# A change to a kernel

A Trainium2 kernel in raw Bass. Each change is traced through the code before it is run; then its result is given, and at the end why.

## The inputs

From the reference program:

~~~python
kernel_name = 'mk_gnn_preln_d2_gnn_r32_90ce99'
~~~

The reference program's inputs, by name, type and shape:

~~~text
x: float32 [3125, 128]
src: int32 [53125]
dst: int32 [53125]
edge_attr_64: float32 [53125, 64]
edge_weight: float32 [53125]
L0_gnn_W_lin: float32 [128, 128]
L0_gnn_b_lin: float32 [128]
L0_gnn_W_edge: float32 [64, 128]
L0_gnn_b_edge: float32 [128]
L1_gnn_W1: float32 [128, 128]
L1_gnn_b1: float32 [128]
L1_gnn_W2: float32 [128, 128]
L1_gnn_b2: float32 [128]
~~~

## The kernel

This version passes the check below. Parts that the changes do not touch are left out, as marked.

~~~python
from contextlib import ExitStack
import concourse.bass as bass
from concourse import mybir
F32 = mybir.dt.float32
BF16 = mybir.dt.bfloat16
I32 = mybir.dt.int32
ALU = mybir.AluOpType
ACT = mybir.ActivationFunctionType
P = 128
BANK = 512
def build_graph_layers(nc, x, src, dst, edge_attr, edge_weight, W_lin, b_lin, W_edge, b_edge,
                       W1, b1, W2, b2, out):
    N, D = x.shape
    E, DE = edge_attr.shape
    T = -(-N // P)
    NP = T * P
    NR = N - (T - 1) * P
    C = -(-E // P)
    ER = E - (C - 1) * P
    K = 4
    PL = C // K
    LROW = K * P
    LR = E - (PL - 1) * LROW
    DX = DE + 2
    NB = -(-NP // BANK)
    EPS = 1e-5
    assert C % K == 0 and PL <= P and D == P and DX <= P
    TC = T + 1
    REC = DE + 8
    STG = 2
    NSTG = 4
    UNIT = STG * NSTG
    UNITS = C // UNIT
    assert C % UNIT == 0 and T % 2 == 1
    table = nc.dram_tensor("node_table", [NP, D], F32, kind="Internal").ap()
    records = nc.dram_tensor("records", [T * P * TC, REC], F32, kind="Internal").ap()
    wmat = nc.dram_tensor("wmat", [NP, NP], F32, kind="Internal").ap()
    with ExitStack() as ctx:
        def sb(name, shape, dt=F32):
            return ctx.enter_context(nc.sbuf_tensor(name, shape, dt))
        def sem(name):
            return ctx.enter_context(nc.semaphore(name))
        def psum(name, shape, dt=F32):
            return ctx.enter_context(nc.psum_tensor(name, shape, dt))
        x_sb = sb("x_sb", [P, T, D])
        z_sb = sb("z_sb", [P, T, D])
# ... lines 47 to 54 left out
        onehot = arena[:, NP:3 * NP].rearrange("p (k n) -> p k n", k=2)
        arena_b = arena[:, :].bitcast(BF16)
        oh_src = arena_b[:, 0:T * C].rearrange("p (j c) -> p j c", j=T)
        oh_dst = arena_b[:, T * C:2 * T * C]
        rec = sb("rec", [P, 2, TC, REC])
        stage = sb("stage", [P, NSTG, STG, REC])
        metaX = sb("metaX", [P, C, 8])
        metaP = sb("metaP", [P, 3, C])
        edge_acc = sb("edge_acc", [P, T, DX])
        last_row = sb("last_row", [P, D])
        ohd = sb("ohd", [P, 4, P], BF16)
        ohs = sb("ohs", [P, 4, P])
        ohw = sb("ohw", [P, 4, 3, P], BF16)
        hslot = sb("hslot", [P, 4, D])
        iotaF = sb("iotaF", [P, P])
        iotaB = sb("iotaB", [P, P], BF16)
        iotaD = sb("iotaD", [P, P], BF16)
        pcol = sb("pcol", [P, 1])
        ident = sb("ident", [P, P])
        identB = sb("identB", [P, P], BF16)
# ... lines 75 to 78 left out
        ones_col = sb("ones_col", [P, 1])
        listI = sb("listI", [P, 2, LROW + 1], I32)
        listF = sb("listF", [P, 3, LROW])
        ti = sb("ti", [P, 3, C], I32)
        tf = sb("tf", [P, 6, C])
        shiB = sb("shiB", [P, C], BF16)
        tb = sb("tb", [P, C], BF16)
        cumB = sb("cumB", [T, C], BF16)
        before = sb("before", [P, C])
        bad = sb("bad", [P, 4])
        cnt = sb("cnt", [P, 5 * T])
        flagI = sb("flagI", [1, 1], I32)
        slotF = sb("slotF", [P, 2, 3])
        slotI = sb("slotI", [P, 2, 1], I32)
        erow = sb("erow", [P, 2, DX])
# ... lines 94 to 97 left out
        be = sb("be", [P, D])
# ... lines 99 to 110 left out
        acc = psum("acc", [P, 8 * BANK])
        work = [acc[:, (6 + q) * BANK:(7 + q) * BANK] for q in range(2)]
        x_in = sem("x_in")
# ... lines 114 to 116 left out
        pool_consts = sem("pool_consts")
        consts = sem("consts")
# ... lines 119 to 122 left out
        hi_ready = sem("hi_ready")
        oh_src_ready = sem("oh_src_ready")
        oh_dst_ready = sem("oh_dst_ready")
# ... lines 126 to 130 left out
        pairs_copied = sem("pairs_copied")
        count_done = sem("count_done")
        bad_ready = sem("bad_ready")
        bad_done = sem("bad_done")
        flag_ready = sem("flag_ready")
        ln_var = sem("ln_var")
        ln_std = sem("ln_std")
        z_ready = sem("z_ready")
        table_out = sem("table_out")
        gen_consts = sem("gen_consts")
# ... lines 141 to 148 left out
        scattered = [sem(f"scattered{k}") for k in range(NSTG)]
        rec_in = [sem(f"rec_in{k}") for k in range(2)]
        ohd_ready = sem("ohd_ready")
        ohw_ready = sem("ohw_ready")
        built = sem("built")
        evac = sem("evac")
        diag_taken = sem("diag_taken")
        edge_added = sem("edge_added")
# ... lines 157 to 176 left out
        HALF = C // 2
        banks = [(b * BANK, min(NP, (b + 1) * BANK)) for b in range(NB)]
        block = ctx.enter_context(nc.Block())
        def sorted_fits(eng):
            eng.wait_ge(flag_ready, 1)
            return eng.value_load(flagI[0:1, 0:1], min_val=0, max_val=1)
        def build_tiles(eng, body):
            for par in range(2):
                body(0, par)
            with eng.Fori(1, T // 2) as tt:
                for par in range(2):
                    body(tt, par)
            body(T // 2, 0)
        @block.sync
        def _(sp):
# ... lines 192 to 210 left out
            sp.dma_start(we[0:DE, :], W_edge).then_inc(weights_in, 16)
            sp.dma_start(we[DE:DE + 1, :], b_lin.rearrange("(a d) -> a d", a=1)).then_inc(weights_in, 16)
            sp.dma_start(be[DE:DE + 1, :], b_edge.rearrange("(a d) -> a d", a=1)).then_inc(weights_in, 16)
            sp.dma_start(b1s[:, :], b1.rearrange("(a d) -> a d", a=1).broadcast_to([P, D])).then_inc(weights_in, 16)
            sp.dma_start(b2s[:, :], b2.rearrange("(a d) -> a d", a=1).broadcast_to([P, D])).then_inc(weights_in, 16)
            fast = sorted_fits(sp)
            with sp.If(fast):
                def stage_load(unit, k, last=False):
                    row = unit * (UNIT * P) + k * (STG * P)
                    if last:
                        at = (C - STG) * P
                        sp.dma_start(stage[:, k, 0, 0:DE], edge_attr[at:at + P, :]).then_inc(stage_in[k], 16)
                        sp.dma_start(stage[0:ER, k, 1, 0:DE], edge_attr[at + P:E, :]).then_inc(stage_in[k], 16)
                    else:
                        sp.dma_start(stage[:, k, :, 0:DE],
                                     edge_attr[bass.ds(row, STG * P), :].rearrange("(c p) f -> p c f", p=P)).then_inc(stage_in[k], 16)
                    sp.dma_start(stage[:, k, :, DE:REC],
                                 metaX[:, bass.ds(unit * UNIT + k * STG, STG), :]).then_inc(stage_in[k], 16)
                for k in range(NSTG):
                    stage_load(0, k)
                with sp.Fori(0, UNITS - 2) as n:
                    for k in range(NSTG):
                        sp.wait_ge(scattered[k], n * (16 * STG) + 16 * STG)
                        stage_load(n + 1, k)
                for k in range(NSTG):
                    sp.wait_ge(scattered[k], (UNITS - 1) * 16 * STG)
                    stage_load(UNITS - 1, k, last=(k == NSTG - 1))
                for k in range(NSTG):
                    sp.wait_ge(scattered[k], UNITS * 16 * STG)
                for t in range(2):
                    sp.dma_start(rec[:, t, :, :], records[t * P * TC:(t + 1) * P * TC, :]
                                 .rearrange("(p j) r -> p j r", p=P)).then_inc(rec_in[t], 16)
                with sp.Fori(1, T // 2) as tt:
                    for par in range(2):
                        sp.wait_ge(built, tt * (2 * TC) + ((par - 1) * TC + 4))
                        sp.dma_start(rec[:, par, :, :], records[bass.ds(tt * (2 * P * TC) + par * P * TC, P * TC), :]
                                     .rearrange("(p j) r -> p j r", p=P)).then_inc(rec_in[par], 16)
                sp.wait_ge(built, (T - 2) * TC + 4)
                sp.dma_start(rec[:, 0, :, :], records[(T - 1) * P * TC:T * P * TC, :]
                             .rearrange("(p j) r -> p j r", p=P)).then_inc(rec_in[0], 16)
                sp.wait_ge(w_stored, 1)
                sp.wait_ge(sum_done, 1)
                for r in range(2):
                    if r:
                        sp.wait_ge(w_used, T + 4)
                    with sp.Fori(0, T // 4) as q:
                        for k in range(4):
                            sp.wait_ge(w_used, q * 4 + (k + 1 + r * T))
                            sp.dma_start(wslot[:, k, :], wmat[bass.ds(q * (4 * P) + k * P, P), :]).then_inc(w_in[k], 16)
                    sp.wait_ge(w_used, (r + 1) * T)
                    sp.dma_start(wslot[:, 0, :], wmat[(T - 1) * P:T * P, :]).then_inc(w_in[0], 16)
            with sp.Else():
                sp.wait_ge(zeros_out, 16 * T)
                with sp.Fori(0, HALF - 1) as i:
                    for k in range(2):
                        sp.wait_ge(chunk_done, 2 * i + k + 1)
                        sp.dma_start(erow[:, k, 0:DE], edge_attr[bass.ds(i * (2 * P) + k * P, P), :]).then_inc(erow_in[k], 16)
                sp.wait_ge(chunk_done, C - 1)
                sp.dma_start(erow[:, 0, 0:DE], edge_attr[(C - 2) * P:(C - 1) * P, :]).then_inc(erow_in[0], 16)
                sp.wait_ge(chunk_done, C)
                sp.dma_start(erow[0:ER, 1, 0:DE], edge_attr[(C - 1) * P:E, :]).then_inc(erow_in[1], 16)
                for r in range(3):
                    sp.wait_ge(z_ready, r + 1)
                    if r:
                        sp.wait_ge(sum_done, r + 1)
                    sp.dma_start(table.rearrange("(t p) f -> p t f", p=P), z_sb[:, :, :]).then_inc(table_out, 16)
                    sp.wait_ge(table_out, 16 * (r + 1))
            sp.wait_ge(out_ready, 1)
            sp.dma_start(out[0:(T - 1) * P, :].rearrange("(t p) f -> p t f", p=P), z_sb[:, 0:T - 1, :]).then_inc(out_done, 16)
            sp.dma_start(out[(T - 1) * P:N, :], z_sb[0:NR, T - 1, :]).then_inc(out_done, 16)
            sp.wait_ge(out_done, 32)
        @block.gpsimd
        def _(pool):
            pool.memset(listI[:, 0, :], -1).then_inc(pads_set, 1)
            pool.memset(listI[:, 1, :], N - 1).then_inc(pads_set, 1)
            pool.memset(listF[:, 2, :], 0.0).then_inc(pads_set, 1)
            pool.iota(iotaF[:, :], [[1, P]], base=0, channel_multiplier=0,
                      allow_small_or_imprecise_dtypes=True).then_inc(pool_consts, 1)
            pool.iota(pcol[:, :], [[0, 1]], base=0, channel_multiplier=1,
                      allow_small_or_imprecise_dtypes=True).then_inc(pool_consts, 1)
            pool.memset(rec[:, 0, :, :], 0.0).then_inc(pads_set, 1)
            pool.memset(x_sb[:, T - 1, :], 0.0).then_inc(pads_set, 1)
            pool.memset(we[:, :], 0.0).then_inc(pads_set, 1)
            pool.memset(zeros[:, :], 0.0).then_inc(pool_consts, 1)
            pool.memset(ones_col[:, :], 1.0).then_inc(pool_consts, 1)
            pool.memset(metaX[:, :, 0:1], 1.0).then_inc(pool_consts, 1)
            pool.memset(edge_acc[:, :, :], 0.0).then_inc(pool_consts, 1)
            pool.wait_ge(hi_ready, 2)
            for t in range(T):
                last = pool.tensor_scalar(oh_dst.rearrange("p (c t) -> p c t", t=T)[:, :, t], tf[:, 1, :], float(t), None,
                                          ALU.is_equal)
            last.then_inc(oh_dst_ready, 1)
            fast = sorted_fits(pool)
            with pool.If(fast):
                pool.wait_ge(zeros_out, 16 * T)
                def scatter(k, c, n=P):
                    pool.indirect_dma_start(
                        out=records[:, :], out_offset=bass.IndirectOffsetOnAxis(
                            ap=stage[0:n, k, c, REC - 1:REC].bitcast(I32), axis=0),
                        in_=stage[0:n, k, c, :], in_offset=None).then_inc(scattered[k], 16)
                with pool.Fori(0, UNITS - 1) as n:
                    for k in range(NSTG):
# ... lines 313 to 316 left out
                for k in range(NSTG):
                    pool.wait_ge(stage_in[k], UNITS * 32 + (16 if k == NSTG - 1 else 0))
                    for c in range(STG):
                        scatter(k, c, ER if k == NSTG - 1 and c == STG - 1 else P)
            with pool.Else():
                pool.iota(iota_n, [[1, NP]], base=0, channel_multiplier=0,
                          allow_small_or_imprecise_dtypes=True).then_inc(gen_consts, 1)
                pool.memset(erow[:, :, :], 1.0).then_inc(gen_consts, 1)
                for r in range(3):
                    pool.wait_ge(table_out, 16 * (r + 1))
                    with pool.Fori(0, HALF) as i:
                        for k in range(2):
# ... lines 329 to 331 left out
                            pool.indirect_dma_start(
                                out=gath[:, k, :], out_offset=None, in_=table[:, :],
                                in_offset=bass.IndirectOffsetOnAxis(ap=slotI[:, k, :], axis=0)).then_inc(gath_in[k], 16)
        @block.scalar
        def _(act):
            act.wait_ge(ln_var, 1)
            act.activation(std[:, :], std[:, :], ACT.Sqrt).then_inc(ln_std, 1)
            def copy_sums(done, dstT, n):
                act.wait_ge(sum_done, done)
                for lo, hi in banks:
                    act.activation(dstT[0:n, lo:hi], acc[0:n, lo:hi], ACT.Copy).then_inc(sum_copied, 1)
            fast = sorted_fits(act)
            with act.If(fast):
                def weigh(tt, u):
                    s, j = u % 4, u % TC
                    act.wait_ge(ohd_ready, tt * (2 * TC) + u + 1)
                    act.activation(ohw[:, s, 2, :], ohs[:, s, :], ACT.Copy,
                                   scale=rec[:, (u // TC) % 2, j, DE + 4:DE + 5]).then_inc(ohw_ready, 1)
                AHEAD = 2
                def take_last(t):
                    act.wait_ge(last_added, t)
                    act.activation(last_row[:, :], work[0][:, 3 * P:4 * P], ACT.Copy).then_inc(last_taken, 1)
                def store_row(tt, par):
                    act.wait_ge(row_ready, tt * 2 + (par + 1))
                    at = wmat[bass.ds(tt * (2 * P) + par * P, P), :]
                    act.dma_start(at, rows[:, par, 1, :]).then_inc(w_out[par], 16)
                def tile(tt, par):
                    t = tt * 2 + par
                    first = isinstance(tt, int) and tt == 0 and par == 0
                    before_ = (tt, 0) if par else (tt - 1, 1)
                    for j in range(TC):
                        u = par * TC + j
                        if not (isinstance(tt, int) and tt == T // 2 and j + AHEAD >= TC):
                            weigh(tt, u + AHEAD)
                        if j == 0:
                            act.wait_ge(row_summed, t + 1)
                            act.wait_ge(edge_added, t + 1)
                        if j == 1:
                            act.activation(hslot[:, par, :], z_sb[:, bass.ds(t, 1), :].rearrange("p a f -> p (a f)"),
                                           ACT.Copy).then_inc(h_ready, 1)
                        if j == 3 and not first:
                            store_row(*before_)
                        if j == TC - 1:
                            if not first:
                                act.wait_ge(w_out[1 - par], before_[0] * 16 + 16)
                            continue
                        act.wait_ge(built, tt * (2 * TC) + (u + 5))
                        if j == 4 and not first:
                            take_last(tt * 2 + par)
                        act.activation(rows[:, par, :, j * P:(j + 1) * P],
                                       work[j % 2][:, 0:2 * P].rearrange("p (m n) -> p m n", m=2), ACT.Copy)
                        act.activation(edge_row[:, par, j, :], work[j % 2][:, 2 * P:2 * P + DX], ACT.Copy).then_inc(evac, 1)
# ... lines 384 to 414 left out
                    def copy_z(t, k, n):
                        act.wait_ge(w_used, n)
                        act.activation(hslot[:, k, :], z_sb[:, bass.ds(t, 1), :].rearrange("p a f -> p (a f)"),
                                       ACT.Copy).then_inc(h_ready, 1)
# ... lines 419 to 424 left out
        def _(pe):
# ... lines 426 to 428 left out
            for f in range(3):
                for k in range(K):
                    mm = pe.transpose(acc[:, f * BANK + k * PL:f * BANK + (k + 1) * PL],
                                      listF[0:PL, f, k * P:(k + 1) * P], ident[0:PL, 0:PL])
            mm.then_inc(lists_t, 1)
            pe.wait_ge(oh_src_ready, 1)
            tot = acc[0:T, 7 * BANK:7 * BANK + C]
            for j in range(T):
                mm = pe.matmul(tot, pick[:, T - 1 - j:2 * T - 1 - j], oh_src[:, j, :], start=(j == 0), stop=(j == T - 1))
            mm.then_inc(tot_done, 1)
            pe.wait_ge(cum_ready, 1)
            for j in range(T):
# ... lines 441 to 443 left out
                pe.matmul(o, triB[:, :], oh_src[:, j, :], start=True, stop=False)
                pe.matmul(o, spread[:, j, :], cumB[:, :], start=False, stop=True).then_inc(rank_done, 1)
            pe.wait_ge(oh_dst_ready, 1)
            G = 5
            pairs = acc[0:G * T, 5 * BANK:5 * BANK + G * T].rearrange("p (c j) -> p c j", c=G)
            src_by_chunk = oh_src.rearrange("p j c -> p c j")
            pe.matmul(pairs, oh_dst[:, 0:G * T], src_by_chunk[:, 0:G, :], start=True, stop=False, skip_group_check=True)
            with pe.Fori(1, C // G) as q:
                pe.matmul(pairs, oh_dst[:, bass.ds(q * (G * T), G * T)], src_by_chunk[:, bass.ds(q * G, G), :],
                          start=False, stop=False, skip_group_check=True)
            mm = pe.matmul(pairs[0:T, 0, :], oh_dst[:, (C // G) * G * T:C * T], src_by_chunk[:, C - 1, :],
                           start=False, stop=True, skip_group_check=True)
            mm.then_inc(pairs_done, 1)
            pe.wait_ge(pairs_copied, 1)
            for g in range(G):
                mm = pe.matmul(acc[0:T, 4 * BANK:4 * BANK + T], ident[0:G * T, g * T:(g + 1) * T],
                               cnt[0:G * T, g * T:(g + 1) * T], start=(g == 0), stop=(g == G - 1))
            mm.then_inc(count_done, 1)
            pe.wait_ge(bad_ready, 1)
            pe.matmul(acc[0:1, 4 * BANK + 64:4 * BANK + 65], bad[:, 2:3], ones_col[:, :], start=True, stop=True).then_inc(bad_done, 1)
            def clear_sums(n, bs):
                for lo, hi in bs:
                    pe.matmul(acc[0:n, lo:hi], zeros[:, 0:n], zeros[:, 0:hi - lo], start=True, stop=False,
                              skip_group_check=True)
# ... lines 468 to 493 left out
            with pe.If(fast):
# ... lines 495 to 497 left out
                def sum_row(tt, par):
                    t = tt * 2 + par
                    pe.wait_ge(row_ready, t + 1)
                    pe.wait_ge(h_ready, t + 1)
                    for lo, hi in banks[:6]:
                        pe.matmul(acc[:, lo:hi], hslot[:, par, :], rows[:, par, 0, lo:hi], start=False, stop=False,
                                  skip_group_check=True)
                def sum_row_last(par):
                    pe.matmul(work[0][:, 3 * P:4 * P], hslot[:, par, :], rows[:, par, 0, 6 * BANK:NP],
                              start=True, stop=True, skip_group_check=True).then_inc(row_summed, 1)
                def chunk(tt, par, j):
                    u = par * TC + j
                    s, b = u % 4, work[j % 2]
                    pe.wait_ge(ohw_ready, tt * (2 * TC) + (u + 1))
                    if j >= 2:
                        pe.wait_ge(evac, tt * (2 * T) + (par * T + j - 1))
# ... lines 514 to 517 left out
                            pe.wait_ge(diag_taken, tt * 2 + par)
                    if j == 4 and not (isinstance(tt, int) and tt == 0 and par == 0):
                        sum_row_last(1 - par)
                    ohs_b = ohs[:, s, :].bitcast(BF16).rearrange("p (n h) -> p n h", h=2)[:, :, 1]
                    pe.matmul(b[:, 0:P], ohd[:, s, :], ohs_b, start=True, stop=True, skip_group_check=True)
                    for m in range(3):
                        pe.matmul(b[:, P:2 * P], ohd[:, s, :], ohw[:, s, m, :], start=(m == 0),
                                  stop=(m == 2 and j < TC - 1), skip_group_check=True)
                    if j == TC - 1:
                        pe.matmul(b[:, P:2 * P], identB[:, :], identB[:, :], start=False, stop=True, skip_group_check=True)
                    pe.matmul(b[:, 2 * P:2 * P + DX], ohs[:, s, :], rec[:, par, j, 0:DX], start=True, stop=True,
                              skip_group_check=True).then_inc(built, 1)
                def tile(tt, par):
                    for j in range(TC):
                        chunk(tt, par, j)
                        if j == 3 and par:
                            sum_row(tt, 0)
                        elif j == 3 and not (isinstance(tt, int) and tt == 0):
                            sum_row(tt - 1, 1)
# ... lines 537 to 541 left out
                pe.sem_inc(sum_done, 1)
                pe.wait_ge(edge_added, T + 2)
                for g in range(-(-T // 4)):
                    if g == 0:
# ... lines 546 to 571 left out
                        def w_tile(k, w_at, h_at):
                            pe.wait_ge(w_in[k], w_at)
                            pe.wait_ge(h_ready, h_at)
                            for lo, hi in banks:
                                mm = pe.matmul(acc[:, lo:hi], hslot[:, k, :], wslot[:, k, lo:hi], start=False,
                                               stop=False, skip_group_check=True)
                            return mm
# ... lines 579 to 597 left out
        def _(dve):
            chain = [0]
            def link(ins):
                chain[0] += 1
                ins.then_inc(dve_chain, 1)
                dve.wait_ge(dve_chain, chain[0])
            def wide(col):
                return col.unsqueeze(2).broadcast_to([P, T, D])
            def layer_norm_relu(r):
                for t in range(T):
                    last = dve.bn_stats(stats[:, t, :], x_sb[:, t, :])
                link(last)
                for t in range(T):
                    last = dve.bn_aggr(mv[:, t, :], stats[:, t, :])
                link(last)
                dve.tensor_scalar(std[:, :], mv[:, :, 1], EPS, None, ALU.add).then_inc(ln_var, 1)
                dve.wait_ge(ln_std, r + 1)
                link(dve.reciprocal(rstd[:, :], std[:, :]))
                link(dve.tensor_tensor(z_sb[:, :, :], x_sb[:, :, :], wide(mv[:, :, 0]), ALU.subtract))
                link(dve.tensor_tensor(z_sb[:, :, :], z_sb[:, :, :], wide(rstd[:, :]), ALU.mult))
            dve.wait_ge(pool_consts, 2)
            dve.tensor_scalar(ident[:, :], iotaF[:, :], pcol[:, :], None, ALU.is_equal)
            dve.tensor_scalar(identB[:, :], iotaF[:, :], pcol[:, :], None, ALU.is_equal)
            dve.tensor_scalar(triB[:, :], iotaF[:, :], pcol[:, :], None, ALU.is_gt)
            dve.tensor_scalar(pick[:, :], iotaF[:, 0:2 * T - 1], float(T - 1), None, ALU.is_equal)
            dve.tensor_scalar(spread[:, :, :], iotaF[0:T, 0:T].unsqueeze(2).broadcast_to([T, T, P]), pcol[0:T, :], None,
                              ALU.is_equal)
            dve.tensor_scalar(sel[:, :], pcol[:, :], float(DE + 1), None, ALU.is_equal)
            dve.tensor_scalar(iotaD[:, :], iotaF[:, :], 1.0, None, ALU.add)
            dve.tensor_copy(iotaB[:, :], iotaF[:, :]).then_inc(consts, 1)
            dve.wait_ge(lists_in, 16 * 7)
            for f in range(2):
                dve.tensor_copy(listF[:, f, :], listI[:, f, 0:LROW]).then_inc(lists_f, 1)
            dve.wait_ge(lists_t, 1)
            for f in range(3):
# ... lines 633 to 635 left out
            S_HI, D_HI, WR, POS, S_LO, D_LO = range(6)
# ... lines 637 to 639 left out
            dve.tensor_scalar(ti[:, 2, :], ti[:, 0, :], 7, None, ALU.arith_shift_right)
            link(dve.tensor_scalar(listI[:, 0, 0:C], ti[:, 1, :], 7, None, ALU.arith_shift_right))
            dve.tensor_copy(shiB[:, :], ti[:, 2, :])
            dve.tensor_copy(tf[:, S_HI, :], ti[:, 2, :]).then_inc(hi_ready, 1)
            dve.tensor_copy(tf[:, D_HI, :], listI[:, 0, 0:C]).then_inc(hi_ready, 1)
            dve.wait_ge(hi_ready, 2)
            for j in range(T):
                last = dve.tensor_scalar(oh_src[:, j, :], shiB[:, :], float(j), None, ALU.is_equal)
            last.then_inc(oh_src_ready, 1)
            link(dve.memset(before[:, :], 0.0))
            tot = acc[0:T, 7 * BANK:7 * BANK + C]
            dve.wait_ge(tot_done, 1)
            dve.wait_ge(pool_consts, 6)
            link(dve.tensor_copy(tf[0:T, POS, :], tot))
            link(dve.tensor_tensor_scan(tf[0:T, WR, :], ones_col[0:T, :].broadcast_to([T, C]),
# ... lines 655 to 657 left out
            link(dve.tensor_scalar(ti[0:T, 2, :], ti[0:T, 2, :], 255, None, ALU.bitwise_and))
            dve.tensor_copy(cumB[:, :], ti[0:T, 2, :]).then_inc(cum_ready, 1)
            for j in range(T):
                dve.wait_ge(rank_done, j + 1)
                if j:
                    dve.wait_ge(rank_taken, j)
                last = dve.copy_predicated(before[:, :], oh_src[:, j, :].bitcast(mybir.dt.uint16),
                                           acc[:, (j % 4) * BANK:(j % 4) * BANK + C])
                last.then_inc(rank_taken, 1)
            dve.wait_ge(rank_taken, T)
            link(dve.tensor_copy(ti[:, 2, :], before[:, :]))
# ... lines 669 to 679 left out
            link(dve.scalar_tensor_tensor(out=tf[:, WR, :], in0=before[:, :], scalar=1.0 / P, in1=tf[:, WR, :],
                                          op0=ALU.mult, op1=ALU.mult))
            link(dve.tensor_tensor(tf[:, POS, :], tf[:, POS, :], tf[:, WR, :], ALU.add))
            dve.tensor_copy(metaX[:, :, 7].bitcast(I32), tf[:, POS, :])
            dve.tensor_scalar(ti[:, 0, :], ti[:, 0, :], P - 1, None, ALU.bitwise_and)
            link(dve.tensor_scalar(ti[:, 1, :], ti[:, 1, :], P - 1, None, ALU.bitwise_and))
            dve.tensor_scalar(metaX[:, :, 5], ti[:, 1, :], 1.0, None, ALU.add)
            dve.tensor_copy(metaX[:, :, 6], ti[:, 0, :])
            dve.tensor_copy(metaX[:, :, 1], metaP[:, 2, :])
            link(dve.tensor_copy(tb[:, :], metaP[:, 2, :]))
            dve.tensor_copy(metaX[:, :, 2], tb[:, :])
            link(dve.tensor_tensor(tf[:, WR, :], metaP[:, 2, :], tb[:, :], ALU.subtract))
            link(dve.tensor_copy(tb[:, :], tf[:, WR, :]))
            dve.tensor_copy(metaX[:, :, 3], tb[:, :])
            link(dve.tensor_tensor(metaX[:, :, 4], tf[:, WR, :], tb[:, :], ALU.subtract))
            G = 5
            dve.wait_ge(pairs_done, 1)
            dve.tensor_copy(cnt[0:G * T, :], acc[0:G * T, 5 * BANK:5 * BANK + G * T]).then_inc(pairs_copied, 1)
            link(dve.memset(bad[:, :], 0.0))
            link(dve.tensor_tensor(listF[0:PL, 0, 0:LROW - 1], listF[0:PL, 1, 0:LROW - 1], listF[0:PL, 1, 1:LROW], ALU.is_gt))
            link(dve.tensor_reduce(bad[0:PL, 0:1], listF[0:PL, 0, 0:LROW - 1], mybir.AxisListType.X, ALU.add))
            link(dve.tensor_tensor(bad[0:PL - 1, 3:4], listF[0:PL - 1, 1, LROW - 1:LROW], listI[0:PL - 1, 1, LROW:LROW + 1], ALU.is_gt))
            dve.wait_ge(count_done, 1)
            link(dve.scalar_tensor_tensor(out=cnt[0:T, 0:T], in0=ident[0:T, 0:T], scalar=-float(P),
                                          in1=acc[0:T, 4 * BANK:4 * BANK + T], op0=ALU.mult, op1=ALU.add))
            link(dve.tensor_reduce(bad[0:T, 1:2], cnt[0:T, 0:T], mybir.AxisListType.X, ALU.max))
            link(dve.tensor_scalar(bad[0:T, 1:2], bad[0:T, 1:2], -float(P), 0.0, ALU.add, ALU.max))
            link(dve.tensor_tensor(bad[:, 2:3], bad[:, 0:1], bad[:, 1:2], ALU.add))
            dve.tensor_tensor(bad[:, 2:3], bad[:, 2:3], bad[:, 3:4], ALU.add).then_inc(bad_ready, 1)
            dve.wait_ge(bad_done, 1)
            dve.tensor_scalar(flagI[:, :], acc[0:1, 4 * BANK + 64:4 * BANK + 65], 0.0, None, ALU.is_equal).then_inc(flag_ready, 1)
            dve.wait_ge(x_in, 32)
            layer_norm_relu(0)
            dve.tensor_scalar(z_sb[:, :, :], z_sb[:, :, :], 0.0, None, ALU.max).then_inc(z_ready, 1)
            dve.wait_ge(weights_in, 16 * 8)
            dve.tensor_tensor(we[DE:DE + 1, :], we[DE:DE + 1, :], be[DE:DE + 1, :], ALU.add).then_inc(bias_sum, 1)
            def take_slots(n, i, k):
                dve.tensor_copy(slotF[:, k, :], metaP[:, :, bass.ds(2 * i + k, 1)].rearrange("p f a -> p (f a)")).then_inc(ew_ready, 1)
            def one_hot(k):
                dve.tensor_scalar(onehot[:, k, :], iota_n, slotF[:, k, 0:1], None, ALU.is_equal).then_inc(oh_ready, 1)
            def weigh_rows(r):
                with dve.Fori(0, HALF) as i:
                    for k in range(2):
                        n = 2 * i + k + 1
                        dve.wait_ge(chunk_done, n + (r + 1) * C)
                        take_slots(n, i, k)
                        dve.tensor_copy(slotI[:, k, :], metaP[:, 1, bass.ds(2 * i + k, 1)]).then_inc(idx_ready, 1)
                        dve.wait_ge(ew_ready, n + (r + 1) * C)
                        one_hot(k)
                        dve.wait_ge(gath_in[k], i * 16 + 16 + r * HALF * 16)
                        dve.tensor_scalar(msg[:, k, :], gath[:, k, :], ones_col[:, :] if r == 0 else slotF[:, k, 2:3],
                                          None, ALU.mult).then_inc(msg_ready, 1)
            fast = sorted_fits(dve)
            with dve.If(fast):
# ... lines 734 to 736 left out
                def one_hots(tt, u):
                    par, j, s = (u // TC) % 2, u % TC, u % 4
                    r = rec[:, par, j, :]
                    if j == 0:
                        dve.wait_ge(rec_in[par], tt * 16 + (16 + 16 * (u // (2 * TC))))
                    dve.wait_ge(built, tt * (2 * TC) + (u + 1))
                    dve.tensor_scalar(ohd[:, s, :], iotaD[:, :], r[:, DE + 5:DE + 6], None, ALU.is_equal)
                    dve.tensor_scalar(ohs[:, s, :], iotaF[:, :], r[:, DE + 6:DE + 7], None, ALU.is_equal)
                    for m in range(2):
                        last = dve.tensor_scalar(ohw[:, s, m, :], iotaB[:, :], r[:, DE + 6:DE + 7],
                                                 r[:, DE + 2 + m:DE + 3 + m], ALU.is_equal, ALU.mult)
                    last.then_inc(ohd_ready, 1)
                AHEAD = 3
                def tile(tt, par):
                    t = tt * 2 + par
                    for j in range(TC):
                        u = par * TC + j
                        if j == 9 and not (isinstance(tt, int) and tt == 0 and par == 0):
                            add_last(t - 1)
                        if not (isinstance(tt, int) and tt == T // 2 and j + AHEAD >= TC):
                            one_hots(tt, u + AHEAD)
                    u = par * TC + TC - 1
                    b = work[(TC - 1) % 2]
                    dve.wait_ge(built, tt * (2 * TC) + (u + 5))
                    dve.wait_ge(evac, tt * (2 * T) + (par * T + T))
                    dst_ = rows[:, par, :, bass.ds(t * P, P)]
                    dve.tensor_tensor(dst_, dst_, b[:, 0:2 * P].rearrange("p (m n) -> p m n", m=2),
                                      ALU.add).then_inc(row_ready, 1)
                    at = edge_acc[:, bass.ds(t, 1), :].rearrange("p a f -> p (a f)")
                    dve.wait_ge(edge_added, t + 2)
                    dve.tensor_tensor(at, at, b[:, 2 * P:2 * P + DX], ALU.add).then_inc(diag_taken, 1)
                    dve.wait_ge(diag_taken, t + 1)
                    dve.tensor_tensor(edge_acc[:, :, :], edge_acc[:, :, :], edge_row[:, par, :, :],
                                      ALU.add).then_inc(edge_added, 1)
                def add_last(t):
                    dve.wait_ge(last_taken, t + 1)
                    dve.tensor_tensor(sumT[:, 6 * BANK:NP], sumT[:, 6 * BANK:NP], last_row[:, :],
                                      ALU.add).then_inc(last_added, 1)
# ... lines 775 to 818 left out
_INS = ['x', 'src', 'dst', 'edge_attr_64', 'edge_weight', 'L0_gnn_W_lin', 'L0_gnn_b_lin', 'L0_gnn_W_edge',
        'L0_gnn_b_edge', 'L1_gnn_W1', 'L1_gnn_b1', 'L1_gnn_W2', 'L1_gnn_b2']
def kernel(**inputs):
# ... lines 822 to 827 left out
    for name in _INS:
        a = _np.ascontiguousarray(inputs[name])
        arrays[f"in_{name}_dram"] = a
        args.append(nc.dram_tensor(f"in_{name}_dram", a.shape, _mybir.dt.from_np(a.dtype), kind="ExternalInput").ap())
    out = nc.dram_tensor("out_dram", inputs["x"].shape, _mybir.dt.float32, kind="ExternalOutput").ap()
# ... lines 833 to 836 left out
~~~

## The check

Each version is built for the chip and then run in the instruction-level simulator with its race detector on. The run must end, and the outputs must be finite and agree with the reference within bounds. A version can fail by a data race, a semaphore race, a deadlock, NaN or inf, wrong values, a read of memory that it has not written, or a refusal by the build. The simulator fills memory that was never written with NaN and refuses most reads of bytes that still belong to an earlier tile.

## Change 1, to the kernel above

~~~diff
--- before.py
+++ after.py
@@ -26,7 +26,8 @@
     EPS = 1e-5
     assert C % K == 0 and PL <= P and D == P and DX <= P
     TC = T + 1
-    REC = DE + 8
+    MX = 6
+    REC = DE + MX
     STG = 2
     NSTG = 4
     UNIT = STG * NSTG
@@ -55,20 +56,19 @@
         onehot = arena[:, NP:3 * NP].rearrange("p (k n) -> p k n", k=2)
         arena_b = arena[:, :].bitcast(BF16)
         oh_src = arena_b[:, 0:T * C].rearrange("p (j c) -> p j c", j=T)
-        oh_dst = arena_b[:, T * C:2 * T * C]
+        oh_dst = arena_b[:, T * C:2 * T * C].rearrange("p (j c) -> p j c", j=T)
         rec = sb("rec", [P, 2, TC, REC])
         stage = sb("stage", [P, NSTG, STG, REC])
-        metaX = sb("metaX", [P, C, 8])
+        metaX = sb("metaX", [P, C, MX])
         metaP = sb("metaP", [P, 3, C])
         edge_acc = sb("edge_acc", [P, T, DX])
         last_row = sb("last_row", [P, D])
-        ohd = sb("ohd", [P, 4, P], BF16)
+        ohd = sb("ohd", [P, 4, P])
         ohs = sb("ohs", [P, 4, P])
-        ohw = sb("ohw", [P, 4, 3, P], BF16)
+        ohw = sb("ohw", [P, 4, P])
         hslot = sb("hslot", [P, 4, D])
         iotaF = sb("iotaF", [P, P])
-        iotaB = sb("iotaB", [P, P], BF16)
-        iotaD = sb("iotaD", [P, P], BF16)
+        iotaD = sb("iotaD", [P, P])
         pcol = sb("pcol", [P, 1])
         ident = sb("ident", [P, P])
         identB = sb("identB", [P, P], BF16)
@@ -82,11 +82,15 @@
         ti = sb("ti", [P, 3, C], I32)
         tf = sb("tf", [P, 6, C])
         shiB = sb("shiB", [P, C], BF16)
-        tb = sb("tb", [P, C], BF16)
+        dhiB = sb("dhiB", [P, C], BF16)
         cumB = sb("cumB", [T, C], BF16)
         before = sb("before", [P, C])
         bad = sb("bad", [P, 4])
         cnt = sb("cnt", [P, 5 * T])
+        rowsum = sb("rowsum", [T, 1])
+        upto = sb("upto", [T, T])
+        unitF = sb("unitF", [1, T])
+        unitI = sb("unitI", [1, T + 1], I32)
         flagI = sb("flagI", [1, 1], I32)
         slotF = sb("slotF", [P, 2, 3])
         slotI = sb("slotI", [P, 2, 1], I32)
@@ -131,6 +135,8 @@
         pairs_copied = sem("pairs_copied")
         count_done = sem("count_done")
         bad_ready = sem("bad_ready")
+        rowsum_ready = sem("rowsum_ready")
+        cum_done = sem("cum_done")
         bad_done = sem("bad_done")
         flag_ready = sem("flag_ready")
         ln_var = sem("ln_var")
@@ -228,26 +234,32 @@
                                  metaX[:, bass.ds(unit * UNIT + k * STG, STG), :]).then_inc(stage_in[k], 16)
                 for k in range(NSTG):
                     stage_load(0, k)
-                with sp.Fori(0, UNITS - 2) as n:
-                    for k in range(NSTG):
-                        sp.wait_ge(scattered[k], n * (16 * STG) + 16 * STG)
-                        stage_load(n + 1, k)
+                def next_units(first, end):
+                    with sp.If(first < end):
+                        with sp.Fori(first, end) as n:
+                            for k in range(NSTG):
+                                sp.wait_ge(scattered[k], n * (16 * STG) + 16 * STG)
+                                stage_load(n + 1, k)
+                def unit(t):
+                    return sp.value_load(unitI[0:1, bass.ds(t, 1)], min_val=0, max_val=UNITS - 2)
+                def load_records(t, par):
+                    sp.wait_ge(edge_added, t + 1)
+                    sp.dma_start(rec[:, par, :, :], records[bass.ds(t * (P * TC), P * TC), :]
+                                 .rearrange("(p j) r -> p j r", p=P)).then_inc(rec_in[par], 16)
+                with sp.Fori(0, (T - 3) // 2) as tt:
+                    for par in range(2):
+                        next_units(unit(tt * 2 + par), unit(tt * 2 + (par + 1)))
+                        load_records(tt * 2 + par, par)
+                next_units(unit(T - 3), unit(T - 2))
+                load_records(T - 3, (T - 3) % 2)
+                next_units(unit(T - 2), UNITS - 2)
                 for k in range(NSTG):
                     sp.wait_ge(scattered[k], (UNITS - 1) * 16 * STG)
                     stage_load(UNITS - 1, k, last=(k == NSTG - 1))
                 for k in range(NSTG):
                     sp.wait_ge(scattered[k], UNITS * 16 * STG)
-                for t in range(2):
-                    sp.dma_start(rec[:, t, :, :], records[t * P * TC:(t + 1) * P * TC, :]
-                                 .rearrange("(p j) r -> p j r", p=P)).then_inc(rec_in[t], 16)
-                with sp.Fori(1, T // 2) as tt:
-                    for par in range(2):
-                        sp.wait_ge(built, tt * (2 * TC) + ((par - 1) * TC + 4))
-                        sp.dma_start(rec[:, par, :, :], records[bass.ds(tt * (2 * P * TC) + par * P * TC, P * TC), :]
-                                     .rearrange("(p j) r -> p j r", p=P)).then_inc(rec_in[par], 16)
-                sp.wait_ge(built, (T - 2) * TC + 4)
-                sp.dma_start(rec[:, 0, :, :], records[(T - 1) * P * TC:T * P * TC, :]
-                             .rearrange("(p j) r -> p j r", p=P)).then_inc(rec_in[0], 16)
+                for t in (T - 2, T - 1):
+                    load_records(t, t % 2)
                 sp.wait_ge(w_stored, 1)
                 sp.wait_ge(sum_done, 1)
                 for r in range(2):
@@ -261,6 +273,7 @@
                     sp.dma_start(wslot[:, 0, :], wmat[(T - 1) * P:T * P, :]).then_inc(w_in[0], 16)
             with sp.Else():
                 sp.wait_ge(zeros_out, 16 * T)
+                sp.wait_ge(gen_consts, 2)
                 with sp.Fori(0, HALF - 1) as i:
                     for k in range(2):
                         sp.wait_ge(chunk_done, 2 * i + k + 1)
@@ -295,18 +308,13 @@
             pool.memset(ones_col[:, :], 1.0).then_inc(pool_consts, 1)
             pool.memset(metaX[:, :, 0:1], 1.0).then_inc(pool_consts, 1)
             pool.memset(edge_acc[:, :, :], 0.0).then_inc(pool_consts, 1)
-            pool.wait_ge(hi_ready, 2)
-            for t in range(T):
-                last = pool.tensor_scalar(oh_dst.rearrange("p (c t) -> p c t", t=T)[:, :, t], tf[:, 1, :], float(t), None,
-                                          ALU.is_equal)
-            last.then_inc(oh_dst_ready, 1)
             fast = sorted_fits(pool)
             with pool.If(fast):
                 pool.wait_ge(zeros_out, 16 * T)
                 def scatter(k, c, n=P):
                     pool.indirect_dma_start(
                         out=records[:, :], out_offset=bass.IndirectOffsetOnAxis(
-                            ap=stage[0:n, k, c, REC - 1:REC].bitcast(I32), axis=0),
+                            ap=stage[0:n, k, c, DE + 4:DE + 5].bitcast(I32), axis=0),
                         in_=stage[0:n, k, c, :], in_offset=None).then_inc(scattered[k], 16)
                 with pool.Fori(0, UNITS - 1) as n:
                     for k in range(NSTG):
@@ -345,8 +353,8 @@
                 def weigh(tt, u):
                     s, j = u % 4, u % TC
                     act.wait_ge(ohd_ready, tt * (2 * TC) + u + 1)
-                    act.activation(ohw[:, s, 2, :], ohs[:, s, :], ACT.Copy,
-                                   scale=rec[:, (u // TC) % 2, j, DE + 4:DE + 5]).then_inc(ohw_ready, 1)
+                    act.activation(ohw[:, s, :], ohs[:, s, :], ACT.Copy,
+                                   scale=rec[:, (u // TC) % 2, j, DE + 1:DE + 2]).then_inc(ohw_ready, 1)
                 AHEAD = 2
                 def take_last(t):
                     act.wait_ge(last_added, t)
@@ -447,11 +455,12 @@
             G = 5
             pairs = acc[0:G * T, 5 * BANK:5 * BANK + G * T].rearrange("p (c j) -> p c j", c=G)
             src_by_chunk = oh_src.rearrange("p j c -> p c j")
-            pe.matmul(pairs, oh_dst[:, 0:G * T], src_by_chunk[:, 0:G, :], start=True, stop=False, skip_group_check=True)
+            dst_by_chunk = oh_dst.rearrange("p j c -> p c j")
+            pe.matmul(pairs, dst_by_chunk[:, 0:G, :], src_by_chunk[:, 0:G, :], start=True, stop=False, skip_group_check=True)
             with pe.Fori(1, C // G) as q:
-                pe.matmul(pairs, oh_dst[:, bass.ds(q * (G * T), G * T)], src_by_chunk[:, bass.ds(q * G, G), :],
+                pe.matmul(pairs, dst_by_chunk[:, bass.ds(q * G, G), :], src_by_chunk[:, bass.ds(q * G, G), :],
                           start=False, stop=False, skip_group_check=True)
-            mm = pe.matmul(pairs[0:T, 0, :], oh_dst[:, (C // G) * G * T:C * T], src_by_chunk[:, C - 1, :],
+            mm = pe.matmul(pairs[0:T, 0, :], dst_by_chunk[:, C - 1, :], src_by_chunk[:, C - 1, :],
                            start=False, stop=True, skip_group_check=True)
             mm.then_inc(pairs_done, 1)
             pe.wait_ge(pairs_copied, 1)
@@ -459,6 +468,9 @@
                 mm = pe.matmul(acc[0:T, 4 * BANK:4 * BANK + T], ident[0:G * T, g * T:(g + 1) * T],
                                cnt[0:G * T, g * T:(g + 1) * T], start=(g == 0), stop=(g == G - 1))
             mm.then_inc(count_done, 1)
+            pe.wait_ge(rowsum_ready, 1)
+            pe.matmul(acc[0:1, 4 * BANK + 128:4 * BANK + 128 + T], rowsum[:, :], upto[:, :], start=True,
+                      stop=True).then_inc(cum_done, 1)
             pe.wait_ge(bad_ready, 1)
             pe.matmul(acc[0:1, 4 * BANK + 64:4 * BANK + 65], bad[:, 2:3], ones_col[:, :], start=True, stop=True).then_inc(bad_done, 1)
             def clear_sums(n, bs):
@@ -518,11 +530,10 @@
                             pe.wait_ge(diag_taken, tt * 2 + par)
                     if j == 4 and not (isinstance(tt, int) and tt == 0 and par == 0):
                         sum_row_last(1 - par)
-                    ohs_b = ohs[:, s, :].bitcast(BF16).rearrange("p (n h) -> p n h", h=2)[:, :, 1]
-                    pe.matmul(b[:, 0:P], ohd[:, s, :], ohs_b, start=True, stop=True, skip_group_check=True)
-                    for m in range(3):
-                        pe.matmul(b[:, P:2 * P], ohd[:, s, :], ohw[:, s, m, :], start=(m == 0),
-                                  stop=(m == 2 and j < TC - 1), skip_group_check=True)
+                    upper = [o[:, s, :].bitcast(BF16).rearrange("p (n h) -> p n h", h=2)[:, :, 1] for o in (ohd, ohs)]
+                    pe.matmul(b[:, 0:P], upper[0], upper[1], start=True, stop=True, skip_group_check=True)
+                    pe.matmul(b[:, P:2 * P], ohd[:, s, :], ohw[:, s, :], start=True, stop=(j < TC - 1),
+                              skip_group_check=True)
                     if j == TC - 1:
                         pe.matmul(b[:, P:2 * P], identB[:, :], identB[:, :], start=False, stop=True, skip_group_check=True)
                     pe.matmul(b[:, 2 * P:2 * P + DX], ohs[:, s, :], rec[:, par, j, 0:DX], start=True, stop=True,
@@ -622,9 +633,9 @@
             dve.tensor_scalar(pick[:, :], iotaF[:, 0:2 * T - 1], float(T - 1), None, ALU.is_equal)
             dve.tensor_scalar(spread[:, :, :], iotaF[0:T, 0:T].unsqueeze(2).broadcast_to([T, T, P]), pcol[0:T, :], None,
                               ALU.is_equal)
+            dve.tensor_scalar(upto[:, :], iotaF[0:T, 0:T], pcol[0:T, :], None, ALU.is_ge)
             dve.tensor_scalar(sel[:, :], pcol[:, :], float(DE + 1), None, ALU.is_equal)
-            dve.tensor_scalar(iotaD[:, :], iotaF[:, :], 1.0, None, ALU.add)
-            dve.tensor_copy(iotaB[:, :], iotaF[:, :]).then_inc(consts, 1)
+            dve.tensor_scalar(iotaD[:, :], iotaF[:, :], 1.0, None, ALU.add).then_inc(consts, 1)
             dve.wait_ge(lists_in, 16 * 7)
             for f in range(2):
                 dve.tensor_copy(listF[:, f, :], listI[:, f, 0:LROW]).then_inc(lists_f, 1)
@@ -640,12 +651,16 @@
             dve.tensor_scalar(ti[:, 2, :], ti[:, 0, :], 7, None, ALU.arith_shift_right)
             link(dve.tensor_scalar(listI[:, 0, 0:C], ti[:, 1, :], 7, None, ALU.arith_shift_right))
             dve.tensor_copy(shiB[:, :], ti[:, 2, :])
+            dve.tensor_copy(dhiB[:, :], listI[:, 0, 0:C])
             dve.tensor_copy(tf[:, S_HI, :], ti[:, 2, :]).then_inc(hi_ready, 1)
             dve.tensor_copy(tf[:, D_HI, :], listI[:, 0, 0:C]).then_inc(hi_ready, 1)
             dve.wait_ge(hi_ready, 2)
             for j in range(T):
                 last = dve.tensor_scalar(oh_src[:, j, :], shiB[:, :], float(j), None, ALU.is_equal)
             last.then_inc(oh_src_ready, 1)
+            for t in range(T):
+                last = dve.tensor_scalar(oh_dst[:, t, :], dhiB[:, :], float(t), None, ALU.is_equal)
+            last.then_inc(oh_dst_ready, 1)
             link(dve.memset(before[:, :], 0.0))
             tot = acc[0:T, 7 * BANK:7 * BANK + C]
             dve.wait_ge(tot_done, 1)
@@ -680,19 +695,16 @@
             link(dve.scalar_tensor_tensor(out=tf[:, WR, :], in0=before[:, :], scalar=1.0 / P, in1=tf[:, WR, :],
                                           op0=ALU.mult, op1=ALU.mult))
             link(dve.tensor_tensor(tf[:, POS, :], tf[:, POS, :], tf[:, WR, :], ALU.add))
-            dve.tensor_copy(metaX[:, :, 7].bitcast(I32), tf[:, POS, :])
+            dve.tensor_copy(metaX[:, :, 4].bitcast(I32), tf[:, POS, :])
             dve.tensor_scalar(ti[:, 0, :], ti[:, 0, :], P - 1, None, ALU.bitwise_and)
             link(dve.tensor_scalar(ti[:, 1, :], ti[:, 1, :], P - 1, None, ALU.bitwise_and))
-            dve.tensor_scalar(metaX[:, :, 5], ti[:, 1, :], 1.0, None, ALU.add)
-            dve.tensor_copy(metaX[:, :, 6], ti[:, 0, :])
-            dve.tensor_copy(metaX[:, :, 1], metaP[:, 2, :])
-            link(dve.tensor_copy(tb[:, :], metaP[:, 2, :]))
-            dve.tensor_copy(metaX[:, :, 2], tb[:, :])
-            link(dve.tensor_tensor(tf[:, WR, :], metaP[:, 2, :], tb[:, :], ALU.subtract))
-            link(dve.tensor_copy(tb[:, :], tf[:, WR, :]))
-            dve.tensor_copy(metaX[:, :, 3], tb[:, :])
-            link(dve.tensor_tensor(metaX[:, :, 4], tf[:, WR, :], tb[:, :], ALU.subtract))
+            dve.tensor_scalar(metaX[:, :, 3], ti[:, 1, :], 1.0, None, ALU.add)
+            dve.tensor_copy(metaX[:, :, 2], ti[:, 0, :])
+            link(dve.tensor_copy(metaX[:, :, 1], metaP[:, 2, :]))
             G = 5
+            dve.wait_ge(x_in, 32)
+            layer_norm_relu(0)
+            dve.tensor_scalar(z_sb[:, :, :], z_sb[:, :, :], 0.0, None, ALU.max).then_inc(z_ready, 1)
             dve.wait_ge(pairs_done, 1)
             dve.tensor_copy(cnt[0:G * T, :], acc[0:G * T, 5 * BANK:5 * BANK + G * T]).then_inc(pairs_copied, 1)
             link(dve.memset(bad[:, :], 0.0))
@@ -700,17 +712,23 @@
             link(dve.tensor_reduce(bad[0:PL, 0:1], listF[0:PL, 0, 0:LROW - 1], mybir.AxisListType.X, ALU.add))
             link(dve.tensor_tensor(bad[0:PL - 1, 3:4], listF[0:PL - 1, 1, LROW - 1:LROW], listI[0:PL - 1, 1, LROW:LROW + 1], ALU.is_gt))
             dve.wait_ge(count_done, 1)
+            dve.tensor_reduce(rowsum[:, :], acc[0:T, 4 * BANK:4 * BANK + T], mybir.AxisListType.X, ALU.add).then_inc(rowsum_ready, 1)
             link(dve.scalar_tensor_tensor(out=cnt[0:T, 0:T], in0=ident[0:T, 0:T], scalar=-float(P),
                                           in1=acc[0:T, 4 * BANK:4 * BANK + T], op0=ALU.mult, op1=ALU.add))
             link(dve.tensor_reduce(bad[0:T, 1:2], cnt[0:T, 0:T], mybir.AxisListType.X, ALU.max))
             link(dve.tensor_scalar(bad[0:T, 1:2], bad[0:T, 1:2], -float(P), 0.0, ALU.add, ALU.max))
             link(dve.tensor_tensor(bad[:, 2:3], bad[:, 0:1], bad[:, 1:2], ALU.add))
+            dve.wait_ge(cum_done, 1)
+            link(dve.memset(unitI[:, :], 0))
+            link(dve.tensor_scalar(unitF[:, :], acc[0:1, 4 * BANK + 128:4 * BANK + 128 + T], float(UNIT * P - 1), None, ALU.add))
+            link(dve.tensor_copy(unitI[:, 1:T + 1], unitF[:, :]))
+            link(dve.tensor_scalar(unitI[:, 1:T + 1], unitI[:, 1:T + 1], (UNIT * P).bit_length() - 1, None,
+                                   ALU.arith_shift_right))
+            link(dve.tensor_scalar(unitF[:, 0:1], unitI[:, T - 2:T - 1], float(UNITS - 2), None, ALU.is_gt))
+            link(dve.tensor_tensor(bad[0:1, 2:3], bad[0:1, 2:3], unitF[:, 0:1], ALU.add))
             dve.tensor_tensor(bad[:, 2:3], bad[:, 2:3], bad[:, 3:4], ALU.add).then_inc(bad_ready, 1)
             dve.wait_ge(bad_done, 1)
             dve.tensor_scalar(flagI[:, :], acc[0:1, 4 * BANK + 64:4 * BANK + 65], 0.0, None, ALU.is_equal).then_inc(flag_ready, 1)
-            dve.wait_ge(x_in, 32)
-            layer_norm_relu(0)
-            dve.tensor_scalar(z_sb[:, :, :], z_sb[:, :, :], 0.0, None, ALU.max).then_inc(z_ready, 1)
             dve.wait_ge(weights_in, 16 * 8)
             dve.tensor_tensor(we[DE:DE + 1, :], we[DE:DE + 1, :], be[DE:DE + 1, :], ALU.add).then_inc(bias_sum, 1)
             def take_slots(n, i, k):
@@ -740,12 +758,9 @@
                     if j == 0:
                         dve.wait_ge(rec_in[par], tt * 16 + (16 + 16 * (u // (2 * TC))))
                     dve.wait_ge(built, tt * (2 * TC) + (u + 1))
-                    dve.tensor_scalar(ohd[:, s, :], iotaD[:, :], r[:, DE + 5:DE + 6], None, ALU.is_equal)
-                    dve.tensor_scalar(ohs[:, s, :], iotaF[:, :], r[:, DE + 6:DE + 7], None, ALU.is_equal)
-                    for m in range(2):
-                        last = dve.tensor_scalar(ohw[:, s, m, :], iotaB[:, :], r[:, DE + 6:DE + 7],
-                                                 r[:, DE + 2 + m:DE + 3 + m], ALU.is_equal, ALU.mult)
-                    last.then_inc(ohd_ready, 1)
+                    dve.tensor_scalar(ohd[:, s, :], iotaD[:, :], r[:, DE + 3:DE + 4], None, ALU.is_equal)
+                    dve.tensor_scalar(ohs[:, s, :], iotaF[:, :], r[:, DE + 2:DE + 3], None,
+                                      ALU.is_equal).then_inc(ohd_ready, 1)
                 AHEAD = 3
                 def tile(tt, par):
                     t = tt * 2 + par
~~~

### Trace

1. The hunks in order.
- `MX = 6`, so `REC = DE + 6`. `metaX` has 6 columns and `oh_dst` becomes a `[p, j, c]` view.
- `ohd`, `ohw` and `iotaD` become fp32, and `ohw` has one plane. `iotaB` and `tb` go, `dhiB` arrives.
- New tiles are `rowsum`, `upto`, `unitF` and `unitI`. New semaphores are `rowsum_ready` and `cum_done`.
- SP: stage loads and record loads are interleaved through `next_units`, `unit` and `load_records`. The Else branch waits on `gen_consts`.
- Pool: the `oh_dst` build is removed, and the scatter index moves to column DE+4.
- ACT: `weigh` uses scale column DE+1.
- PE: `dst_by_chunk` is the stationary operand. A new matmul writes acc bank 4, columns 128 to 128+T. There is one weighted matmul per chunk.
- DVE: `upto`, `dhiB` and the `oh_dst` build are added, the metaX columns are renumbered, and layer norm moves earlier. `rowsum`, `unitI` and an extra bad term are added, and `one_hots` writes two tiles.

2. Sizes. `banks[:6]` plus a P-wide rest gives NP = 6*512+128 = 3200, so T = 25 and TC = 26. The arena holds at least 3*NP floats = 19200 bf16, and `2*T*C` must fit, as before. Tile growth in `ohd` is 4*128*2 = 1024 B, while `ohw` falls from 3072 to 2048 B and `metaX` shrinks. Space does not grow in a way that matters.

3. Does the renumbering agree everywhere? metaX column 1 is the weight and rec reads DE+1. Column 2 is the source low part (`ohs` reads DE+2), column 3 is destination low plus one (`ohd` reads DE+3), and column 4 is the position (scatter reads DE+4). `rec[..., 0:DX]` takes DE and DE+1, which are 1.0 and the weight. The columns agree.

4. Who writes metaX column 5? The printed writers are the Pool memset of `0:1` and DVE columns 1, 2, 3 and 4. `stage_load` copies `metaX[:, ds, :]` with all 6 columns into `stage[:, k, :, DE:REC]`, and the scatter then copies it to records. No printed line writes column 5, whereas columns 0 to 7 were all written before. Only DMAs touch it afterwards; no compute operand reads DE+5. This is a possible unwritten read, met after `flag_ready`. Some lines between are left out.

5. Is the fp32 upper-half trick right for `ohd`? The value 1.0 is 0x3F800000, whose high half is bf16 1.0, and index h=1 is the high half. The weighted matmul uses fp32 for both operands. For j = TC-1 the stop is left to the identity matmul. Values hold.

6. Does `oh_dst` reach PE in time? `dhiB` is written before the `hi_ready` increments on the same engine, and DVE waits for `hi_ready` 2. The one-hots follow and the last one increments `oh_dst_ready`. PE waits for 1. The stationary view `[128, 5, 25]` gives 125 columns, matching `pairs` with G*T partitions in c-then-j order.

7. Is the unit bound right? `rowsum[p]` counts edges with destination tile p. `upto[p, n]` is n >= p, so the product is the cumulative count through tile n. `unitI[t+1]` = (cum(t)+1023)>>10. `next_units(unit(t), unit(t+1))` ends at n = end-1 after waiting for scattered[k] >= 32*end. That means units 0..end-1 landed, covering edges below 1024*end >= cum(t). Tile t's records are complete. Units scattered meanwhile carry later destination tiles only, so their rows differ from tile t's.

8. Does the SP loop cover all tiles? `Fori(0, 11)` takes t = 0..21, then 22, then the tail `next_units(unit(23), UNITS-2)`, then 23 and 24. When `first == end` the If skips it, and that bound was already met. A `unitI[T-2]` above UNITS-2 adds to `bad`, so the slow branch is taken. `unitI` is written before `flag_ready` through links.

9. Can `load_records` overwrite rec too early, or hang? DVE waits for `edge_added >= t+2` before tile t's add and PE waits for T+2 at the end, so two increments precede tile 0 (their line is left out). The wait for t+1 means tile t-2 is finished. Its last readers of `rec[par]` precede `built`, and the add follows that. Tile t-2 needs only records of t-2 and t-1 (AHEAD 3), both already issued. No cycle appears.

10. Does moving layer norm block anything? ACT's first act is `wait_ge(ln_var, 1)`, which needs nothing from the flag. DVE then waits for `ln_std` 1, with x loaded by the 32 wait. PE waits on `pairs_copied` only later. This progresses.

11. Now the new bank 4 traffic. After `count_done`, DVE runs
`dve.tensor_reduce(rowsum[:, :], acc[0:T, 4 * BANK:4 * BANK + T], ...).then_inc(rowsum_ready, 1)`
and next
`link(dve.scalar_tensor_tensor(... in1=acc[0:T, 4 * BANK:4 * BANK + T] ...))`.
PE, having finished `count_done`, stands at `pe.wait_ge(rowsum_ready, 1)` and then writes `acc[0:1, 4 * BANK + 128:4 * BANK + 128 + T]`.
Both are on partition 0, quadrant 0, bank 4. Is anything ordering the PE write after the second DVE read?
The increment sits on the reduce, before the read. DVE waits for `cum_done` only five instructions later. PE's next wait is `bad_ready`, after the matmul. So the matmul is free the moment the reduce completes, exactly when the `scalar_tensor_tensor` also becomes ready.

12. Does disjointness of columns save it (0..24 against 128..152)? The Trainium skill's PSUM page says a TensorE write and a VectorE read on one bank and one 32-partition quadrant collide even at disjoint columns, and it asks for semaphores by bank and quadrant. The older flag matmul at column 64 obeys this, since it waits for `bad_ready`, after every bank 4 read. The new matmul does not. Its start flag clears only written bits, so the data of the counts stays intact; the fault is the conflict.

13. The later DVE read of columns 128.. waits for `cum_done` and is ordered. The `bad` matmul follows `bad_ready`, issued after that read. Only the one pair is open.

14. Weighing. The unordered pair in bank 4 lies before `flag_ready`, on every input, and its timing places both instructions at the same moment. The unwritten column 5 comes later, when stage loads begin. The forecast is a PSUM bank conflict between the cumulative matmul and DVE's second read of the counts, with the unwritten column as the second candidate.

Verdict before the run: it fails with a data race (chance of passing: 17 in 100).

### Result

The version was refused by the build.

~~~text
AssertionError: matmul: the stationary operand (lhsT) lowers to [[25600, 128], [1, 5], [416, 25]], which must be a [K, M] pattern with exactly one free dimension (got 3 dims including the partition dim); slice or rearrange lhsT so its free dims merge (the compiler back end: "RHS AP can only have one free dimension")
  line 848, in kernel: build_graph_layers(nc, *args, out)
  line 432, in build_graph_layers: @block.tensor
  line 459, in _: pe.matmul(pairs, dst_by_chunk[:, 0:G, :], src_by_chunk[:, 0:G, :], start=True, stop=False, skip_group_check=True)
~~~

## Trying a fix

The message names the stationary operand of the first `pairs` matmul: partition step 25600 over 128 partitions, then 5 chunks at step 1 and 25 tiles at step 416. With C = 416 and T = 25, `oh_dst` is now tile-major, so `dst_by_chunk[:, 0:G, :]` keeps two free dimensions that cannot merge, where the build admits one. The new `oh_dst` view set this off. The `Fori` matmul has the same slip; the last one, with one chunk, should be regular but needs the same layout. The repair can supply 125 adjacent columns in chunk-then-tile order. Storing `oh_dst` chunk-major does so, and PE slices the flat row. Only DVE's output view becomes strided; the build stays on DVE, from `dhiB`. Reordering `pairs` instead would disturb the diagonal sums.

~~~diff
--- before.py
+++ after.py
@@ -57,5 +57,5 @@
         arena_b = arena[:, :].bitcast(BF16)
         oh_src = arena_b[:, 0:T * C].rearrange("p (j c) -> p j c", j=T)
-        oh_dst = arena_b[:, T * C:2 * T * C].rearrange("p (j c) -> p j c", j=T)
+        oh_dst = arena_b[:, T * C:2 * T * C]
         rec = sb("rec", [P, 2, TC, REC])
         stage = sb("stage", [P, NSTG, STG, REC])
@@ -456,10 +456,9 @@
             pairs = acc[0:G * T, 5 * BANK:5 * BANK + G * T].rearrange("p (c j) -> p c j", c=G)
             src_by_chunk = oh_src.rearrange("p j c -> p c j")
-            dst_by_chunk = oh_dst.rearrange("p j c -> p c j")
-            pe.matmul(pairs, dst_by_chunk[:, 0:G, :], src_by_chunk[:, 0:G, :], start=True, stop=False, skip_group_check=True)
+            pe.matmul(pairs, oh_dst[:, 0:G * T], src_by_chunk[:, 0:G, :], start=True, stop=False, skip_group_check=True)
             with pe.Fori(1, C // G) as q:
-                pe.matmul(pairs, dst_by_chunk[:, bass.ds(q * G, G), :], src_by_chunk[:, bass.ds(q * G, G), :],
+                pe.matmul(pairs, oh_dst[:, bass.ds(q * (G * T), G * T)], src_by_chunk[:, bass.ds(q * G, G), :],
                           start=False, stop=False, skip_group_check=True)
-            mm = pe.matmul(pairs[0:T, 0, :], dst_by_chunk[:, C - 1, :], src_by_chunk[:, C - 1, :],
+            mm = pe.matmul(pairs[0:T, 0, :], oh_dst[:, (C // G) * G * T:C * T], src_by_chunk[:, C - 1, :],
                            start=False, stop=True, skip_group_check=True)
             mm.then_inc(pairs_done, 1)
@@ -660,5 +659,6 @@
             last.then_inc(oh_src_ready, 1)
             for t in range(T):
-                last = dve.tensor_scalar(oh_dst[:, t, :], dhiB[:, :], float(t), None, ALU.is_equal)
+                last = dve.tensor_scalar(oh_dst.rearrange("p (c t) -> p c t", t=T)[:, :, t], dhiB[:, :], float(t), None,
+                                         ALU.is_equal)
             last.then_inc(oh_dst_ready, 1)
             link(dve.memset(before[:, :], 0.0))
~~~

All three stationary operands become single runs of 125, 125 and 25 columns, as in the passing kernel, so this refusal should go. The arena total is unchanged and `oh_dst_ready` still orders the writes. The build stopped before anything ran, so hidden faults weigh heavily: the open bank 4 pair of step 11 and the unwritten `metaX` column 5 of step 4 both remain. Either may well fail the run. Chance of passing: 30 in 100.

The patched version failed with a data race.

~~~text
PsumBankConflict: PSUM bank conflict (core 0): PE WRITE(acc) and the earlier DVE READ(acc) both use PSUM bank 4, partitions 0-31, and nothing orders them: the earlier instruction is DVE instruction #183 and engine PE is only synchronized with DVE instructions through #182. Two engines may not access one 2048-byte PSUM bank within the same 32-partition quadrant at the same time, reads included and whether or not their bytes overlap (here partitions 0-24 on DVE and 0-0 on PE): the bank is one single-ported RAM per partition and the hardware does not arbitrate. On trn2 the NEFF runs to completion and NRT reports TRAINIUM_NC_ERROR_TYPE_PSUM_COLLISION (NRT_EXEC_COMPLETED_WITH_ERR, code 1004), a colliding read can return corrupted data and a colliding Activation or DVE write is mostly dropped; measured for every pairing of a PE write, an Activation read or write and a DVE read or write in one block, clean across quadrants and across banks. Order the two with a semaphore wait, or put them on different banks. (neuron-cc's scheduler fences such pairs, in a pass concourse does not run; Tile se
~~~

### A second try, on top of the first

The first try's fault is gone: the kernel was built and run, and a fault it hid now shows, the one of step 11. PE's write of the cumulative counts (partition 0) meets DVE instruction #183, the `scalar_tensor_tensor` that reads partitions 0-24 of bank 4; `rowsum_ready` on the `tensor_reduce` orders PE only through #182. The message is cut after "Tile se". The repair can put both reads before that increment. Swapping them does so: the `link` finishes the first, the reduce signals after the second, and nothing else reads bank 4 until `cum_done`. A new bank would need a search of left-out uses. The patch also cures step 4's unwritten `metaX` column 5: the Pool memset covers every column, and `pool_consts` 6 precedes the printed DVE writes.

~~~diff
--- before.py
+++ after.py
@@ -307,5 +307,5 @@
             pool.memset(zeros[:, :], 0.0).then_inc(pool_consts, 1)
             pool.memset(ones_col[:, :], 1.0).then_inc(pool_consts, 1)
-            pool.memset(metaX[:, :, 0:1], 1.0).then_inc(pool_consts, 1)
+            pool.memset(metaX[:, :, :], 1.0).then_inc(pool_consts, 1)
             pool.memset(edge_acc[:, :, :], 0.0).then_inc(pool_consts, 1)
             fast = sorted_fits(pool)
@@ -713,7 +713,7 @@
             link(dve.tensor_tensor(bad[0:PL - 1, 3:4], listF[0:PL - 1, 1, LROW - 1:LROW], listI[0:PL - 1, 1, LROW:LROW + 1], ALU.is_gt))
             dve.wait_ge(count_done, 1)
-            dve.tensor_reduce(rowsum[:, :], acc[0:T, 4 * BANK:4 * BANK + T], mybir.AxisListType.X, ALU.add).then_inc(rowsum_ready, 1)
             link(dve.scalar_tensor_tensor(out=cnt[0:T, 0:T], in0=ident[0:T, 0:T], scalar=-float(P),
                                           in1=acc[0:T, 4 * BANK:4 * BANK + T], op0=ALU.mult, op1=ALU.add))
+            dve.tensor_reduce(rowsum[:, :], acc[0:T, 4 * BANK:4 * BANK + T], mybir.AxisListType.X, ALU.add).then_inc(rowsum_ready, 1)
             link(dve.tensor_reduce(bad[0:T, 1:2], cnt[0:T, 0:T], mybir.AxisListType.X, ALU.max))
             link(dve.tensor_scalar(bad[0:T, 1:2], bad[0:T, 1:2], -float(P), 0.0, ALU.add, ALU.max))
~~~

PE's write now follows both DVE reads, and the later read follows `cum_done`, so the bank 4 pair is closed without a cycle: the first DVE read needs only `count_done`. Column 5 holds 1.0, which no compute operand reads. The wider memset would race only with a left-out early DVE write of `metaX`. The run stopped before the flag, so the interleaved record loads remain untested and are the main risk. Chance of passing: 62 in 100.

The patched version passed the check.

The passing run confirms the bank 4 order; the patched version was not run on a chip. The swap cures the conflict and gives up the overlap of PE's cumulative matmul with the second count read. The flat layout takes back only change 1's new view. That `metaX` column 5 was unwritten rests on the printed writers, since some lines are left out; no run reported it or tested the wider memset alone. With the reads left in their first order, a second increment of `rowsum_ready` after the linked second read would also serve, if PE then waited for 2.

## Why change 1 failed

The rule comes from the message: a stationary operand must be `[K, M]` with exactly one free dimension. Two free dims of more than one element each merge only if the outer step equals the inner step times the inner count; here the outer step is 1 and the inner product is 416 * 25. Before change 1, `oh_dst` lay chunk-major and each slice was one contiguous run.

The second fault's rule is the one that step 12 gives. The passing kernel kept both the counts' read and the flag matmul apart because that matmul, the next printed PE write to bank 4, waited for `bad_ready`; the cumulative matmul waited only for `rowsum_ready`, which stood ahead of the second count read.

On a chip. The build refuses this version, so no program exists and nothing reaches a chip.

The trace in hindsight. Step 6 went wrong. It said "The stationary view `[128, 5, 25]` gives 125 columns" and counted elements without working out the steps or asking whether a stationary operand may have two free dims. Only the moving side had been permuted before.

Steps 11 and 12 hold: once the layout was mended, the checker reported that very pair on bank 4. Step 14 ranked it first, although a build refusal comes before any race. The patched version passed, which fits step 7's account of the unit rows. Whether step 4's unwritten metaX column 5 would have been reported is not known, since no run reached it unmended.

To carry over. When a change re-lays a buffer that a matmul uses as lhsT, write out the [step, count] pairs of each stationary slice and confirm that its free dims merge into one; a layout accepted for the moving operand does not show this. Then go on to the races: a build refusal may hide one, and a PE write must be ordered, by one semaphore or several, against every access of another engine to that PSUM bank and quadrant. An increment does not order what its engine does after it, so a later read on that engine needs an order of its own.
